# A change to a kernel

A Trainium2 kernel in raw Bass. Each change is traced through the code before it is run; then its result is given, and at the end why.

## The inputs

From the reference program:

~~~python
kernel_name = 'mk_pixart_resid_d2_seqx_r4_68aa6a'
~~~

The reference program's inputs, by name, type and shape:

~~~text
x: float32 [16, 256, 256]
cond_1024: float32 [16, 256]
ctx_1024: float32 [16, 256, 256]
L0_xcond_W: float32 [256, 256]
L0_xcond_U: float32 [256, 256]
L0_ffn_Win: float32 [256, 64]
L0_ffn_bin_: float32 [64]
L0_ffn_W1: float32 [64, 16]
L0_ffn_b1: float32 [64, 16]
L0_ffn_W2: float32 [64, 16]
L0_ffn_b2: float32 [64]
L0_ffn_Wout: float32 [64, 256]
L0_ffn_bout: float32 [256]
L1_xcond_attn1_wq: float32 [256, 1024]
L1_xcond_attn1_wk: float32 [256, 1024]
L1_xcond_attn1_wv: float32 [256, 1024]
L1_xcond_attn1_wo: float32 [1024, 256]
L1_xcond_attn1_bo: float32 [256]
L1_xcond_attn2_wq: float32 [256, 1024]
L1_xcond_attn2_wk: float32 [256, 1024]
L1_xcond_attn2_wv: float32 [256, 1024]
L1_xcond_attn2_wo: float32 [1024, 256]
L1_xcond_attn2_bo: float32 [256]
L1_xcond_ff_w1: float32 [256, 2048]
L1_xcond_ff_b1: float32 [2048]
L1_xcond_ff_w2: float32 [1024, 256]
L1_xcond_ff_b2: float32 [256]
L1_xcond_norm1_w: float32 [256, 512]
L1_xcond_norm1_b: float32 [512]
L1_xcond_norm2_w: float32 [256, 512]
L1_xcond_norm2_b: float32 [512]
L1_xcond_norm3_w: float32 [256, 512]
L1_xcond_norm3_b: float32 [512]
L1_ffn_router_w: float32 [8, 256]
L1_ffn_wg: float32 [8, 256, 1024]
L1_ffn_wu: float32 [8, 256, 1024]
L1_ffn_wd: float32 [8, 1024, 256]
~~~

## The kernel

This version passes the check below. Parts that the changes do not touch are left out, as marked.

~~~python
from contextlib import ExitStack, contextmanager
import concourse.bass as bass
from concourse import mybir
ALU = mybir.AluOpType
ACT = mybir.ActivationFunctionType
AX = mybir.AxisListType
F32 = mybir.dt.float32
F32R = mybir.dt.float32r
U32 = mybir.dt.uint32
BF16 = mybir.dt.bfloat16
P = 128
class Tally:
# ... lines 13 to 22 left out
    before = [(t, t.base, t.n) for t in tallies]
# ... lines 24 to 32 left out
def build(nc, x_in, cond_in, ctx_in, L0W, L0U, Win, bin_, W1, b1, W2, b2, Wout, bout,
          wq1, wk1, wv1, wo1, bo1, wq2, wk2, wv2, wo2, bo2, ffw1, ffb1, ffw2, ffb2,
          n1w, n1b, n2w, n2b, n3w, n3b, router_w, wg, wu, wd, out):
    B, S, D = x_in.shape
    DK = D // P
    BT = S // P
    GB = 2
    G = B // GB
    GT = GB * BT
# ... lines 42 to 45 left out
    DI = wq1.shape[1]
    DH = 64
    HP = DI // P
# ... lines 49 to 54 left out
    EH = CAP // 2
# ... lines 56 to 61 left out
    CUTS = 2 * HP + NF
# ... lines 63 to 65 left out
    with ExitStack() as ctx:
# ... lines 67 to 70 left out
        bank = [ctx.enter_context(nc.psum_tensor(f"bank{i}", [P, 512], F32)) for i in range(8)]
        attn = sb("attn", [P, NT * D])
        parts = sb("parts", [P, 30208], F32R)
# ... lines 74 to 79 left out
        ctx_nat = sb("ctx_nat", [P, GT, D])
# ... lines 81 to 194 left out
        cbuf = [ctx_nat, xgs[1]]
# ... lines 196 to 201 left out
        raw = [t[:, :, :].rearrange("p t d -> p (t d)") for t in (xg, z, hat, ctx_nat)]
# ... lines 203 to 208 left out
        def raw_sources(i):
            if i < 2 * HP:
                a, cols = i // HP, slice(i % HP * P, (i % HP + 1) * P)
                return wq_t[a][:, :, cols], wk_t[a][:, :, cols]
            f = i - 2 * HP
# ... lines 214 to 248 left out
        def turned_ctx(act, g, k):
            act.wait_ge(ctx_turned, DK * g + k + 1)
            act.activation(ctxT[:, k, :], bank[6][:, :], ACT.Copy).then_inc(ctx_saved, 1)
        def turn_tiles(pe, src, k, b):
            for t in range(GT):
                last = pe.transpose(bank[b][:, t * P:(t + 1) * P], src[:, t, k * P:(k + 1) * P], ident[:, :])
            return last
        def turn_ctx(pe, g, k):
# ... lines 257 to 260 left out
            turn_tiles(pe, ctx_nat, k, 6).then_inc(ctx_turned, 1)
        def front_sp(sp):
# ... lines 263 to 267 left out
            sp.dma_start(ctx_nat[:, :, :], ctx_tiles[:, 0:GT, :]).then_inc(ctx_loaded[0], 16)
# ... lines 269 to 298 left out
            for g in range(G):
                if g + 2 <= G:
# ... lines 301 to 303 left out
                    else:
                        sp.dma_start(ctx_nat[:, :, :], ctx_tiles[:, 0:GT, :]).then_inc(ctxB_loaded, 16)
# ... lines 306 to 361 left out
        def front_act(act):
            def turned(g):
                act.wait_ge(tr_done, 2 * (g + 1))
                act.activation(nT[:, 1, :], bank[1][:, :], ACT.Copy).then_inc(hT_saved, 1)
            def tile_hi(i):
# ... lines 367 to 369 left out
                act.activation(cut_parts(i)[0], raw_tile[i % RT], ACT.Copy).then_inc(cut_hi, 1)
            def piece_hi(j):
                act.wait_ge(raw_in[j % 4], 16 * (j // 4 + 1))
                act.activation(pieces[j][1], staged[j], ACT.Copy).then_inc(raw_hi, 1)
            def exps(k):
                for c in range(PAIRS):
                    act.wait_ge(shifted, PAIRS * k + c + 1)
                    act.activation(attn_pair(k, c), attn_pair(k, c), ACT.Exp).then_inc(exps_ready, 1)
            turned(0)
            for g in range(G):
# ... lines 380 to 388 left out
                for b in range(GB):
                    act.wait_ge(s_done, GB * g + b + 1)
                    act.activation(attn[:, (GT * g + b * DK) * D:(GT * g + (b + 1) * DK) * D], bank[4 + b][:, :],
                                   ACT.Copy).then_inc(s_saved, 1)
                for i in cuts_of[g]:
                    tile_hi(i)
            for k in range(DK):
                turned_ctx(act, 0, k)
                exps(k)
# ... lines 398 to 564 left out
        ctx_cut = sem("ctx_cut")
# ... lines 566 to 596 left out
        v_done = sem("v_done")
        v_ready = sem("v_ready")
# ... lines 599 to 602 left out
        probs_ready = sem("probs_ready")
        pT_done = sem("pT_done")
        pT_saved = sem("pT_saved")
        o_done = sem("o_done")
        o_hi_ready = sem("o_hi_ready")
        o_ready = sem("o_ready")
# ... lines 609 to 616 left out
        x3_normed = sem("x3_normed")
        x3_turned = sem("x3_turned")
        x3T_saved = sem("x3T_saved")
# ... lines 620 to 623 left out
        v_at = [v.rearrange("p (t n) -> p t n", t=BT) for v in cut_b[2:4]]
# ... lines 625 to 630 left out
        relus = [ctx_nat[:, j, :] for j in range(4)]
        RINGS = 4
        gated_p = [[parts_cut[GATED + r // 2 * 2 + i][:, r % 2 * S:(r % 2 + 1) * S] for i in two] for r in range(RINGS)]
        SL = 4 * HP
# ... lines 635 to 646 left out
        def turns_busy(s):
            return s <= 5 or 8 <= s <= 12 or 15 <= s < SL - 2
# ... lines 649 to 754 left out
        with nc.Block() as block:
            @block.sync
            def _(sp):
                def load_tile(n):
# ... lines 759 to 765 left out
                    i = (r // (2 * HP)) * HP + r % HP if r < SL else 2 * HP + (r - SL) % NF
                    sp.dma_start(as_f32(tile_flat[n % NR]), cut_tiles[i]).then_inc(tile_loaded[n % NR], 16)
                def load_ctx(g):
                    sp.dma_start(ctx_nat[:, :, :], ctx_tiles[:, GT * g:GT * (g + 1), :]).then_inc(ctxB_loaded, 16)
# ... lines 770 to 774 left out
                def store_x3n(g):
                    sp.wait_ge(x3_normed, g + 1)
                    sp.dma_start(x3n_tiles[:, GT * g:GT * (g + 1), :], ctx_nat[:, :, :]).then_inc(x3n_stored, 16)
# ... lines 778 to 780 left out
                for g in range(G):
                    for r in range(PER):
# ... lines 783 to 790 left out
                        if r == 13 and g < G - 1:
                            if g:
                                sp.wait_ge(x3n_stored, 16 * g)
                                sp.wait_ge(x3_turned, 2 * g)
# ... lines 795 to 803 left out
            def _(pool):
# ... lines 805 to 817 left out
                def ctx_lo(g):
                    for k in range(DK):
                        pool.wait_ge(ctx_hi, DK * g + k + 1)
                        pool.tensor_tensor(ctx_p[1][:, k, :], ctxT[:, k, :], as_f32(ctx_p[0][:, k, :]),
                                           ALU.subtract).then_inc(ctx_cut, 1)
# ... lines 823 to 845 left out
                def slots(g):
                    x2_apply(g)
                    if g:
                        power(every)
                        pool.wait_ge(x3_stored, 16 * g)
                        pool.wait_ge(x3_normed, g)
# ... lines 852 to 882 left out
            def _(act):
                def hi_ctx(g):
                    for k in range(DK):
                        act.wait_ge(ctx_saved, DK * g + k + 1)
                        act.activation(ctx_p[0][:, k, :], ctxT[:, k, :], ACT.Copy).then_inc(ctx_hi, 1)
                def turned_x1(g, l):
                    act.wait_ge(x1_turned, 2 * g + l + 1)
                    act.activation(nTB[:, :, l * S:(l + 1) * S], bank[7][:, :].rearrange("p (k n) -> p k n", k=DK),
                                   ACT.Copy).then_inc(x1T_saved, 1)
                def turned_x3(g, k, b):
                    act.wait_ge(x3_turned, DK * g + k + 1)
                    act.activation(nT3[:, k, :], bank[b][:, :], ACT.Copy).then_inc(x3T_saved, 1)
# ... lines 895 to 898 left out
                    act.wait_ge(low_ready, g + 1)
                    for j in js:
                        if j >= 4:
                            act.wait_ge(relu_used, INNER * g + j - 3)
                        act.activation(relus[j % 4], lowT, ACT.Relu, scale=small_w[:, 0, j:j + 1],
                                       bias=b1_sb[:, j:j + 1]).then_inc(relu_ready, 1)
                def gelu_of(g, u):
                    if g == 0 and u == 0:
                        act.wait_ge(bias_saved, 1)
                    n, f = UNITS * g + u + 1, u % NF
                    act.wait_ge(unit_done, n)
                    act.activation(gelu[u % 2], bank[up_bank(u)][:, S:2 * S], ACT.Gelu,
                                   bias=ffb1_sb[:, f + NF:f + NF + 1]).then_inc(gelu_ready, 1)
                def gated_hi_of(g, u):
                    act.wait_ge(gated_sum, UNITS * g + u + 1)
                    act.activation(gated_p[u % RINGS][0], bank[up_bank(u)][:, 0:S], ACT.Copy).then_inc(gated_hi, 1)
                def unit(g, u):
                    gelu_of(g, u)
                    gated_hi_of(g, u)
                def lane_hi(n, l, b):
                    act.wait_ge(modulated, n)
                    act.activation(h_p[0][:, :, l * S:(l + 1) * S], bank[b][:, :].rearrange("p (k n) -> p k n", k=DK),
                                   ACT.Copy).then_inc(h_hi_ready, 1)
                def save_qk(g, s):
                    N, b = SL * g + s, qk_bank(s)
                    act.wait_ge(qk_done, N + 1)
                    act.activation(qk_p[N % 2][0][:, 0:S], b[:, 0:S], ACT.Copy, scale=SCALE)
                    act.activation(qk_p[N % 2][0][:, S:2 * S], b[:, S:2 * S], ACT.Copy).then_inc(qk_hi, 1)
                def exps(g, s, u):
                    N = SL * g + s
                    act.wait_ge(negmax_ready, 2 * N + u + 1)
                    for t in range(BT):
                        last = act.activation(probs[N % 2][u][:, t, :], bank[u][:, t * S:(t + 1) * S], ACT.Exp,
                                              bias=nmx[:, u, t:t + 1], accum_out=rsum[:, u, t:t + 1])
                    last.then_inc(exp_ready, 1)
                def save_pT(g, s, u):
                    act.wait_ge(pT_done, 2 * (SL * g + s) + u + 1)
# ... lines 936 to 965 stand in the diff
                        if s in (22, 23):
                            turned_x1(g + 1, s - 22)
                        if s == 24:
                            save_low(g + 1)
                    if s == SL - 1:
                        gated_hi_of(g, 0)
                        gated_hi_of(g, 1)
# ... lines 973 to 979 stand in the diff
                        gelu_of(g, 1)
                    if s == SL - 1:
                        gated_hi_of(g, 2)
                    if g < G - 1:
                        if s in (25, 26):
                            relus_of(g + 1, range(2 * s - 50, 2 * s - 48))
                        if s in (28, 29):
                            relus_of(g + 1, range(s - 24, s - 23))
                def begin(g):
                    save_qk(g, 0)
                    act.wait_ge(v_done, (SL - 1) * g + 1)
                    act.activation(v_at[0][:, :, :], bank[3][:, :].rearrange("p (t n) -> p t n", t=BT),
                                   ACT.Copy).then_inc(v_ready, 1)
                    exps(g, 0, 0)
                    save_qk(g, 1)
# ... lines 995 to 1006 stand in the diff
                                relus_of(g + 1, range(8, 10))
                            if u == 4:
                                relus_of(g + 1, range(10, 12))
                            if 5 <= u < 9:
                                relus_of(g + 1, range(u + 7, u + 8))
                            if u == 10:
                                hi_ctx(g + 1)
                            if u == 13:
                                lane_hi(6 * g + 7, 0, 4)
                piece_hi = front_act(act)
                for l in two:
                    turned_x1(0, l)
                act.wait_ge(setup_small, 16 * SMALL)
                save_low(0)
                relus_of(0, range(INNER))
                hi_ctx(0)
                for j in range(EARLY + 3, len(pieces)):
                    piece_hi(j)
                lane_hi(1, 0, 4)
                begin(0)
                for g in range(G):
                    for s in range(SL):
                        slot(g, s)
                    feed_forward(g, g < G - 1)
                    if g < G - 1:
                        begin(g + 1)
                    else:
                        act.activation(warm[:, 2 * g + 1:2 * g + 2], ones[:, 0:1], ACT.Exp)
                        turned_x3(g, 0, 2)
                        turned_x3(g, 1, 3)
            @block.tensor
            def _(pe):
                def l0_out(g, l):
                    if l == 0:
                        pe.wait_ge(ctx_saved, DK * (g + 1))
                        pe.wait_ge(attn_scaled, DK * (g + 1))
                    elif g:
# ... lines 1044 to 1051 left out
                def turn_x1(g, l):
# ... lines 1053 to 1055 left out
                    turn_one(l, ctx_nat, 7).then_inc(x1_turned, 1)
# ... lines 1057 to 1080 left out
                def turn_normed(g, q):
                    pe.wait_ge(lane_normed, 4 * g + q + 1)
                    turn_lane(lane_of(q), hat, 6 + lane_of(q))
                def turn_first(g, l, b):
                    pe.wait_ge(first_normed, 2 * g + l + 1)
                    turn_lane(l, ctx_nat, b)
# ... lines 1087 to 1095 left out
                def proj_qk(g, s):
                    q = s // HP
# ... lines 1098 to 1107 left out
                def proj_v(m, t, b, o):
                    q, pairs = divmod(m, HP // 2)
                    a, at = q // 2, lane_of(q) * S + t * P
                    for k in range(DK):
                        for n, (i, j) in enumerate(PASSES):
                            last = pe.matmul(bank[b][:, o:o + 2 * P], keys[a][i][:, k, at:at + P],
                                             wv_p[a][j][:, k, pairs * 2 * P:(pairs + 1) * 2 * P],
                                             start=(k == 0 and n == 0), stop=(k == DK - 1 and n == 2))
                    return last
                def scores(g, s):
                    N = SL * g + s
                    for t in range(BT):
                        for n, (i, j) in enumerate(PASSES):
                            for u in two:
                                rows = slice(u * DH, (u + 1) * DH)
                                last = pe.matmul(bank[u][:, t * S:(t + 1) * S], qk_p[N % 2][i][rows, t * P:(t + 1) * P],
                                                 qk_p[N % 2][j][rows, S:2 * S], start=(n == 0), stop=(n == 2))
                                if t == BT - 1 and n == 2:
                                    last.then_inc(scores_done, 1)
                def turn_probs(N):
                    for u in two:
                        for k in range(BT):
                            for t in range(BT):
                                last = pe.transpose(bank[2 + u][:, k * S + t * P:k * S + (t + 1) * P],
                                                    probs[N % 2][u][:, t, k * P:(k + 1) * P], ident[:, :])
                        last.then_inc(pT_done, 1)
                def weigh(s):
                    for k in range(BT):
                        for u in two:
                            o = s % 2 * P + u * DH
                            last = pe.matmul(bank[5][u * DH:(u + 1) * DH, S:2 * S], v_at[s // 2 % 2][:, k, o:o + DH],
                                             pT[u][:, k, :], start=(k == 0), stop=(k == BT - 1))
                    last.then_inc(o_done, 1)
                def attend_out(g, s):
                    q, h = divmod(s, HP)
                    a = q // 2
                    pe.wait_ge(o_ready, SL * g + s + 1)
                    for t in range(BT):
                        for n, (part, w) in enumerate(PASSES):
                            last = pe.matmul(bank[6 + lane_of(q)][:, t * D:(t + 1) * D], o_p[part][:, t * P:(t + 1) * P],
                                             wo_p[a][w][:, h * D:(h + 1) * D], start=(h == 0 and t == 0 and n == 0),
                                             stop=(h == HP - 1 and t == BT - 1 and n == 2), skip_group_check=True)
                    if h == HP - 1:
                        last.then_inc(y_done, 1)
                def h_wait(g, s):
                    q = s // HP
# ... lines 1154 to 1159 stand in the diff
                    if s + 1 < SL:
# ... lines 1161 to 1191 stand in the diff
                        if s in (15, 16):
                            l0_out(g + 1, s - 15)
                        if s in (22, 23):
                            turn_x1(g + 1, s - 22)
                        if s == 24:
                            narrow_low(g + 1)
                        if s == 17:
                            pe.wait_ge(x1_added, 2 * g + 4)
                        if s == 25:
                            pe.wait_ge(low_ready, g + 2)
                    if s == SL - 3:
# ... lines 1203 to 1219 stand in the diff
                    pe.wait_ge(h_ready, 6 * g + 1)
                    proj_qk(g, 0)
                    if g:
                        down(g - 1, UNITS - 1)
                    for t in range(BT):
                        last = proj_v(0, t, 3, t * 2 * P)
                    last.then_inc(v_done, 1)
                    pe.wait_ge(qk_ready, SL * g + 1)
                    scores(g, 0)
# ... lines 1229 to 1235 stand in the diff
                    cols = slice(l * S, (l + 1) * S)
                    for w in (1, 0):
                        for k in range(DK):
                            for n, (i, j) in enumerate(PASSES):
                                last = pe.matmul(bank[up_bank(u)][:, w * S:(w + 1) * S], tile[i][:, w, k, :],
                                                 h_p[j][:, k, cols], start=(k == 0 and n == 0), stop=(k == DK - 1 and n == 2))
                    last.then_inc(unit_done, 1)
                def down(g, u):
                    l, f = divmod(u, NF)
                    pe.wait_ge(gated_ready, UNITS * g + max(u, 1) + 1)
                    for t in range(BT):
                        for n, (i, j) in enumerate(PASSES):
                            last = pe.matmul(bank[6 + l][:, t * D:(t + 1) * D],
                                             gated_p[u % RINGS][i][:, t * P:(t + 1) * P], wff2_p[j][:, f * D:(f + 1) * D],
                                             start=(f == 0 and t == 0 and n == 0),
                                             stop=f == NF - 1 and t == BT - 1 and n == 2, skip_group_check=True)
                    if f == NF - 1:
                        last.then_inc(y_done, 1)
                def feed_forward(g, more):
                    for u in range(3, UNITS):
                        if u == NF:
# ... lines 1257 to 1269 stand in the diff
                    if not more:
                        down(g, UNITS - 1)
                front_pe(pe)
                for l in two:
                    l0_out(0, l)
                embeddings(pe, (0,))
                for l in two:
                    turn_x1(0, l)
                pe.wait_ge(setup_small, 16 * SMALL)
                narrow_low(0)
                embeddings(pe, (1, 2))
                narrow_out(0)
                turn_first(0, 0, 4)
                begin(0)
                for g in range(G):
                    for s in range(SL):
                        slot(g, s)
                    feed_forward(g, g < G - 1)
                    if g < G - 1:
                        begin(g + 1)
                pe.wait_ge(x3_normed, G)
                for k in range(DK):
                    turn_tiles(pe, ctx_nat, k, 2 + k).then_inc(x3_turned, 1)
                pe.wait_ge(x3T_saved, DK * G)
                route(3)
            @block.vector
            def _(dve):
                mine = []
                own, rs, zo = (Tally(mine) for _ in range(3))
                def of(buffer):
                    return lambda t: buffer[:, t, :]
                def stats_of(tiles, src):
                    for t in tiles:
                        dve.bn_stats(stats[:, t, :], src(t)).then_inc(ln_own, 1)
                    dve.wait_ge(ln_own, own.next(len(tiles)))
                    for t in tiles:
                        last = dve.bn_aggr(aggr[:, t, :], stats[:, t, :])
# ... lines 1307 to 1331 left out
                def negmax(N, u):
                    dve.wait_ge(scores_done, 2 * N + u + 1)
                    dve.tensor_reduce(nmx[:, u, :], bank[u][:, :].rearrange("p (t k) -> p t k", t=BT), AX.X, ALU.max,
                                      negate=True).then_inc(negmax_ready, 1)
                def normalise(N, u):
                    dve.wait_ge(exp_ready, 2 * N + u + 1)
                    dve.reciprocal(rrec[:, u, :], rsum[:, u, :]).then_inc(rrec_ready, 1)
                    dve.wait_ge(rrec_ready, 2 * N + u + 1)
                    for t in range(BT):
                        p = probs[N % 2][u][:, t, :]
                        last = dve.tensor_scalar(p, p, rrec[:, u, t:t + 1], None, ALU.mult)
                    last.then_inc(probs_ready, 1)
                def save_pT(N):
                    dve.wait_ge(pT_done, 2 * N + 1)
                    dve.tensor_copy(pT[0][:, :, :], bank[2][:, :].rearrange("p (k q) -> p k q", k=BT)).then_inc(pT_saved, 1)
                def o_lo(N):
                    dve.wait_ge(o_hi_ready, N + 1)
                    dve.tensor_tensor(o_p[1], bank[5][:, S:2 * S], as_f32(o_p[0]), ALU.subtract).then_inc(o_ready, 1)
                def qk_lo(g, s):
                    N, b = SL * g + s, qk_bank(s)
                    dve.wait_ge(qk_hi, N + 1)
                    hi, lo = qk_p[N % 2]
                    dve.scalar_tensor_tensor(lo[:, 0:S], b[:, 0:S], SCALE, as_f32(hi[:, 0:S]), ALU.mult, ALU.subtract)
                    dve.tensor_tensor(lo[:, S:2 * S], b[:, S:2 * S], as_f32(hi[:, S:2 * S]),
                                      ALU.subtract).then_inc(qk_ready, 1)
                def save_logits(g, b):
                    dve.wait_ge(logits_done, g + 1)
                    dve.tensor_copy(logits[:, GT * g:GT * (g + 1), :], bank[b][:, 0:GT * E].rearrange("p (t e) -> p t e", t=GT))
                def attention_added(g, q):
                    l = lane_of(q)
                    if q >= 2:
                        dve.wait_ge(bo2_added, 2 * g + l + 1)
                    elif q == 0:
                        dve.wait_ge(z_started, g + 1)
                    dve.wait_ge(y_done, 6 * g + q + 1)
                    add_lane(l, z, bank[6 + l])
                def attention_stats(q):
                    dve.wait_ge(z_own, zo.now())
                    stats_of(lane_tiles(lane_of(q)), of(z))
                def attention_normed(q):
# ... lines 1372 to 1386 stand in the diff
                    q, j = divmod(s, HP)
# ... lines 1388 to 1402 stand in the diff
                        gated_lo(g, 0)
                        gated_lo(g, 1)
# ... lines 1405 to 1413 stand in the diff
                            if g:
                                x3_stat(0)
                        elif j == 2:
                            lane_lo(6 * g + 2, 1, 7)
                            if g:
                                x3_stat(1)
                        elif j == 3 and g:
                            x3_stat(2)
                            x3_stat(3)
                            x3_aggr()
                        elif j == 4 and g:
                            dve.wait_ge(rstdB_ready, rs.next())
                            x3_apply(0)
                            x3_apply(1)
                        elif j == 5 and g:
                            x3_apply(2)
                            x3_apply(3).then_inc(x3_normed, 1)
                    if g < G - 1:
                        if s in (15, 16):
                            add_x1(g + 1, s - 15)
                        if s in (20, 21):
                            x1_stats(g + 1, s - 20)
                        if s in (21, 22):
                            x1_apply(g + 1, s - 21)
                        if s == 26:
                            narrow(g + 1, range(0, 1))
                        if s == 28:
                            narrow(g + 1, range(1, 2))
                        if s == 29:
                            narrow(g + 1, range(2, 4))
                        if s == 30:
                            narrow(g + 1, range(4, 6))
                    if g == 0 and 1 <= s < DK * PAIRS - 1:
                        scaled(dve, s + 1)
                    if s == SL - 2:
                        gated(g, 0)
                    if s == SL - 1:
                        gated_lo(g, 2)
# ... lines 1452 to 1460 left out
                def x3_apply(t):
                    return dve.tensor_scalar(ctx_nat[:, t, :], z[:, t, :], aggr[:, t, 0:1], rstd[:, t:t + 1],
# ... lines 1463 to 1472 left out
                def x1_apply(g, l):
                    apply_to(lane_tiles(l), of(xgs[g % 2]), of(ctx_nat), x1_normed)
# ... lines 1475 to 1496 left out
                        last.then_inc(relu_used, 1)
                def first_norm(g, l):
                    dve.wait_ge(x2_scaled, 2 * g + l + 1)
                    for t in lane_tiles(l):
                        last = dve.tensor_scalar(ctx_nat[:, t, :], xgs[g % 2][:, t, :], x2_aggr[:, t, 0:1],
                                                 x2_rstd[:, GT + t:GT + t + 1], ALU.subtract, ALU.mult)
                    last.then_inc(first_normed, 1)
                def gated(g, u):
                    f = u % NF
                    dve.wait_ge(gelu_ready, UNITS * g + u + 1)
                    part = bank[up_bank(u)][:, 0:S]
                    dve.scalar_tensor_tensor(part, part, ffb1_sb[:, f:f + 1], gelu[u % 2], ALU.add,
                                             ALU.mult).then_inc(gated_sum, 1)
                def gated_lo(g, u):
                    hi, lo = gated_p[u % RINGS]
                    dve.wait_ge(gated_hi, UNITS * g + u + 1)
                    dve.tensor_tensor(lo, bank[up_bank(u)][:, 0:S], as_f32(hi), ALU.subtract).then_inc(gated_ready, 1)
                def add_x3(g, l):
                    dve.wait_ge(x_taken, 2 * g + l + 1)
                    dve.wait_ge(y_done, 6 * g + 5 + l)
                    add_lane(l, z, bank[6 + l])
                def begin(g):
                    if g:
                        gated(g - 1, UNITS - 1)
                        first_norm(g, 1)
                        gated_lo(g - 1, UNITS - 1)
                    qk_lo(g, 0)
                    negmax(SL * g, 0)
                    negmax(SL * g, 1)
                    if g:
                        add_x3(g - 1, 1)
                        added().then_inc(x3_ready, 1)
                    normalise(SL * g, 0)
                    qk_lo(g, 1)
                    normalise(SL * g, 1)
                    qk_lo(g, 2)
                def feed_forward(g, more):
# ... lines 1534 to 1550 stand in the diff
                    turn_step(g, 3, 4)
# ... lines 1552 to 1557 stand in the diff
                    gated(g, 8)
                    step(14)
                    gated_lo(g, 8)
                    step(15)
                    gated(g, 9)
                    gated_lo(g, 9)
                    gated(g, 10)
                    if more:
                        add_x2(g + 1, 0)
                    gated_lo(g, 10)
                    if more:
                        x2_stats(g + 1, 0)
                    gated(g, 11)
                    add_x3(g, 0)
                    gated_lo(g, 11)
                    if more:
                        add_x2(g + 1, 1)
                        first_norm(g + 1, 0)
                    gated(g, 12)
                    gated_lo(g, 12)
                    if more:
                        x2_stats(g + 1, 1)
                    gated(g, 13)
                    if more:
                        modulate(6 * g + 7, 0, 4, GB * (g + 1))
                    gated_lo(g, 13)
                    gated(g, 14)
                    if more:
                        lane_lo(6 * g + 7, 0, 4)
                    gated_lo(g, 14)
                    if not more:
                        gated(g, 15)
                        gated_lo(g, 15)
                front_dve(dve)
                for l in two:
                    add_x1(0, l)
                for l in two:
# ... lines 1595 to 1625 left out
                apply_to(range(GT), of(z), of(ctx_nat), x3_normed)
                routing_constants(dve)
                save_logits(g, 3)
        with nc.Block() as block:
# ... lines 1630 to 1634 left out
            def _(act):
                act.wait_ge(shifted_lg, 1)
                act.activation(ex, tmp, ACT.Exp).then_inc(exp_lg, 1)
                for j, (_, hi, _) in enumerate(first):
                    act.wait_ge(raw_in[j], 16 * (len(pieces[j::4]) + 1))
                    act.activation(hi, raw[j], ACT.Copy).then_inc(raw_hi, 1)
# ... lines 1641 to 1836 left out
        eo_tile = [hat[:, t, :] if t < GT else ctx_nat[:, t - GT, :] for t in range(ET)]
        GATE, UP = (0, 1, 4), (2, 3, 5)
# ... lines 1839 to 1846 left out
        with nc.Block() as block:
# ... lines 1848 to 1907 left out
            def _(act):
                mine = []
                tu, up, ap_, gl, dn = (Tally(mine) for _ in range(5))
                def hi_xT():
                    act.wait_ge(turned_e, tu.next())
                    for b, o, n in TURN:
                        act.activation(xT_p[0][:, o:o + n], bank[b][:, 0:n], ACT.Copy).then_inc(xT_hi, 1)
                def expert(e, more):
                    for u in range(UPS):
                        f, h, r = u // 2, u % 2, u % RING_U
                        act.wait_ge(up_done, up.next())
# ... lines 1919 to 1921 left out
                        act.activation(act_p[0][:, o:o + EH], bank[UP[r]][:, 0:EH], ACT.Copy).then_inc(act_hi, 1)
                    if more:
                        act.wait_ge(gu_loaded, gl.next(32))
                        for j in range(4):
                            act.activation(piece(gu_p[0], j), piece(raw_gu, j), ACT.Copy).then_inc(gu_hi, 1)
# ... lines 1927 to 1929 left out
                    for t in (1, 3):
                        act.wait_ge(down_done, dn.next(2))
                        act.activation(eo_tile[t], bank[DOWN[t]][:, 0:D], ACT.Copy,
# ... lines 1933 to 1990 left out
            def _(dve):
# ... lines 1992 to 1998 left out
                def expert(e, more):
                    for u in range(UPS):
                        f, h, r = u // 2, u % 2, u % RING_U
                        dve.wait_ge(silu_ready, sl.next())
                        up = bank[UP[r]][:, 0:EH]
                        dve.tensor_tensor(up, up, silu[r], ALU.mult).then_inc(act_product, 1)
                        dve.wait_ge(act_hi, ah.next())
                        o = f * CAP + h * EH
                        dve.tensor_tensor(act_p[1][:, o:o + EH], up, as_f32(act_p[0][:, o:o + EH]),
# ... lines 2008 to 2049 left out
~~~

## The check

Each version is built for the chip and then run in the instruction-level simulator with its race detector on. The run must end, and the outputs must be finite and agree with the reference within bounds. A version can fail by a data race, a semaphore race, a deadlock, NaN or inf, wrong values, a read of memory that it has not written, or a refusal by the build. The simulator fills memory that was never written with NaN and refuses most reads of bytes that still belong to an earlier tile. The race detector takes semaphore waits and drains, with what follows from them, as order. Queue order serves between TensorE's matmuls and transposes, except in the row-tile case below; on another engine it does not order a compute instruction's write after an earlier compute instruction's read, whatever the distance. It also counts as data races, when nothing orders them, two engines on one PSUM bank and 32-partition quadrant, reads included; two matmuls from different row tiles of one tiling mode into one bank and quadrant; and two Pool instructions in which different Q7 cores both read or both write the same 16 partitions, the cores being counted from each operand's start partition. A wait on an engine's compute instruction covers its earlier compute instructions. Most reads of SBUF or PSUM bytes last written under another tensor's name are refused, padding included.

## Change 1, to the kernel above

~~~diff
--- before.py
+++ after.py
@@ -936,30 +936,32 @@
                     act.activation(pT[u][:, :, :], bank[2 + u][:, :].rearrange("p (k q) -> p k q", k=BT),
                                    ACT.Copy).then_inc(pT_saved, 1)
                 def save_v(g, s):
-                    act.wait_ge(v_done, (SL - 1) * g + s + 2)
-                    act.activation(v_at[(s // 2 + 1) % 2][:, s % 2, :], bank[5][:, 0:2 * P], ACT.Copy).then_inc(v_ready, 1)
+                    act.wait_ge(v_done, (SL - 1) * g + s + 1)
+                    act.activation(v_at[(s + 1) // 2 % 2][:, (s + 1) % 2, :], bank[5][:, 0:2 * P], ACT.Copy).then_inc(v_ready, 1)
                 def o_hi(g, s):
                     act.wait_ge(o_done, SL * g + s + 1)
                     act.activation(o_p[0], bank[5][:, S:2 * S], ACT.Copy).then_inc(o_hi_ready, 1)
                 def slot(g, s):
                     q, j = divmod(s, HP)
-                    if turns_busy(s):
-                        save_pT(g, s, 0)
-                    save_pT(g, s, 1)
+                    if s:
+                        if turns_busy(s):
+                            save_pT(g, s - 1, 0)
+                        save_pT(g, s - 1, 1)
                     if s + 1 < SL:
                         exps(g, s + 1, 0)
-                    if s + 2 < SL:
+                    if 0 < s < SL - 1:
                         save_v(g, s)
-                    if s + 1 < SL:
-                        exps(g, s + 1, 1)
+                    if s + 3 < SL:
+                        save_qk(g, s + 3)
                     if q and j == 4:
                         lane_hi(6 * g + 2 + q, lane_of(q - 1), 6 + lane_of(q - 1))
                     if s == 2:
                         lane_hi(6 * g + 2, 1, 7)
-                    if g and s in (6, 7):
-                        turned_x3(g - 1, s - 6, 7)
-                    if s + 3 < SL:
-                        save_qk(g, s + 3)
+                    if s + 1 < SL:
+                        act.wait_ge(probs_ready, 2 * (SL * g + s) + 2)
+                        exps(g, s + 1, 1)
+                    if g and s in (7, 8):
+                        turned_x3(g - 1, s - 7, 7)
                     if g < G - 1:
                         if s in (13, 14):
                             turned_ctx(act, g + 1, s - 13)
@@ -973,7 +975,8 @@
                         if g < G - 1:
                             relus_of(g + 1, range(6, 8))
                         gelu_of(g, 2)
-                    o_hi(g, s)
+                    if s:
+                        o_hi(g, s - 1)
                     if s == SL - 2:
                         act.activation(warm[:, 2 * g:2 * g + 1], ones[:, 0:1], ACT.Gelu)
                         gelu_of(g, 0)
@@ -995,12 +998,15 @@
                     exps(g, 0, 1)
                     save_qk(g, 2)
                 def feed_forward(g, more):
+                    save_pT(g, SL - 1, 1)
                     for u in range(3, UNITS):
                         gelu_of(g, u)
+                        if u == 3:
+                            o_hi(g, SL - 1)
                         if u == UNITS - 1 and more:
                             act.activation(warm[:, 2 * g + 1:2 * g + 2], ones[:, 0:1], ACT.Exp)
                         gated_hi_of(g, u)
-                        if u == 5:
+                        if u == 6:
                             lane_hi(6 * g + 6, 1, 7)
                         if more:
                             if u == 3:
@@ -1154,6 +1160,11 @@
                     pe.wait_ge(h_ready, 6 * g + (1 + q if q < 2 else q + 1))
                     if q == 2:
                         pe.wait_ge(ctx_cut, DK * (g + 1))
+                def value_product(g, s, latest):
+                    N = SL * g + s
+                    pe.wait_ge(pT_saved, 2 * N + 2)
+                    pe.wait_ge(v_ready, (SL - 1) * g + 1 + latest)
+                    weigh(s)
                 def slot(g, s):
                     N = SL * g + s
                     q, j = divmod(s, HP)
@@ -1161,31 +1172,17 @@
                         pe.wait_ge(qk_ready, N + 2)
                         pe.wait_ge(exp_ready, 2 * N + 2)
                         scores(g, s + 1)
-                    pe.wait_ge(probs_ready, 2 * N + 2)
-                    if s == 0:
-                        pe.wait_ge(v_ready, (SL - 1) * g + 1)
-                    turn_probs(N)
-                    if q and j == 3:
-                        turn_normed(g, q - 1)
-                    if s == 1:
-                        turn_first(g, 1, 7)
-                    if g and s == 6:
-                        pe.wait_ge(x3_normed, g)
-                        turn_tiles(pe, ctx_nat, 0, 7).then_inc(x3_turned, 1)
-                    if g and s == 7:
-                        pe.wait_ge(x3T_saved, DK * (g - 1) + 1)
-                        turn_tiles(pe, ctx_nat, 1, 7).then_inc(x3_turned, 1)
-                    if 0 < s < SL - 2:
-                        pe.wait_ge(o_ready, N)
-                        m = s // 2 + 1
-                        if m == HP:
-                            pe.wait_ge(ctx_cut, DK * (g + 1))
-                        proj_v(m, s % 2, 5, 0).then_inc(v_done, 1)
                     if s + 3 < SL:
                         pe.wait_ge(qk_ready, N + 3)
                         if (s + 3) % HP == 0:
                             h_wait(g, s + 3)
                         proj_qk(g, s + 3)
+                    if 0 < s < SL - 1:
+                        pe.wait_ge(o_ready, N - 1)
+                        m = (s + 1) // 2
+                        if m == HP:
+                            pe.wait_ge(ctx_cut, DK * (g + 1))
+                        proj_v(m, (s + 1) % 2, 5, 0).then_inc(v_done, 1)
                     if g < G - 1:
                         if s in (13, 14):
                             turn_ctx(pe, g + 1, s - 13)
@@ -1203,17 +1200,28 @@
                         pe.wait_ge(qk_ready, N + 3)
                         pe.wait_ge(h_ready, 6 * g + 5)
                         up(g, 0)
+                    if s == SL - 2:
+                        up(g, 1)
                     if s == SL - 1:
                         pe.wait_ge(exp_ready, 2 * SL * (g + 1))
                         up(g, 2)
+                    if s > 1:
+                        attend_out(g, s - 2)
                     if s:
-                        attend_out(g, s - 1)
-                    pe.wait_ge(pT_saved, 2 * N + 2)
-                    pe.wait_ge(v_ready, (SL - 1) * g + min(s, SL - 3) + 2)
-                    weigh(s)
-                    if s == SL - 2:
-                        up(g, 1)
+                        value_product(g, s - 1, min(s, SL - 2))
+                    pe.wait_ge(probs_ready, 2 * N + 2)
+                    turn_probs(N)
+                    if q and j == 3:
+                        turn_normed(g, q - 1)
+                    if s == 1:
+                        turn_first(g, 1, 7)
+                    if g and s == 6:
+                        pe.wait_ge(x3_normed, g)
+                        turn_tiles(pe, ctx_nat, 0, 7).then_inc(x3_turned, 1)
                     if g and s == 7:
+                        pe.wait_ge(x3T_saved, DK * (g - 1) + 1)
+                        turn_tiles(pe, ctx_nat, 1, 7).then_inc(x3_turned, 1)
+                    if g and s == 8:
                         pe.wait_ge(x3T_saved, DK * g)
                         route(7)
                 def begin(g):
@@ -1229,7 +1237,6 @@
                     proj_qk(g, 1)
                     proj_qk(g, 2)
                     pe.wait_ge(x2_scaled, 2 * g + 2)
-                    proj_v(1, 0, 5, 0).then_inc(v_done, 1)
                 def up(g, u):
                     tile = tile_in(PER * g + SL + u)
                     l = u // NF
@@ -1257,13 +1264,16 @@
                             pe.wait_ge(h_ready, 6 * g + 6)
                         up(g, u)
                         if u == 3:
+                            value_product(g, SL - 1, SL - 2)
+                            attend_out(g, SL - 2)
+                        if u == 4:
                             attend_out(g, SL - 1)
                         if more and u == 10:
                             narrow_out(g + 1)
                         if more and u == 13:
                             turn_first(g + 1, 0, 4)
                         down(g, u - 3)
-                        if u == 5:
+                        if u == 6:
                             turn_normed(g, 3)
                     down(g, UNITS - 3)
                     down(g, UNITS - 2)
@@ -1372,15 +1382,15 @@
                     apply_to(lane_tiles(lane_of(q)), of(z), of(hat), lane_normed)
                 def turn_step(g, q, j):
                     l = lane_of(q)
-                    if j == 0:
+                    if j == 1:
                         attention_added(g, q)
-                    elif j == 1:
+                    elif j == 2:
                         attention_stats(q)
-                    elif j == 2:
+                    elif j == 3:
                         attention_normed(q)
-                    elif j == 3:
+                    elif j == 4:
                         modulate(6 * g + 3 + q, 1 + q // 2, 6 + l, GB * g + l)
-                    elif j == 4:
+                    elif j == 5:
                         lane_lo(6 * g + 3 + q, l, 6 + l)
                 def slot(g, s):
                     N = SL * g + s
@@ -1388,15 +1398,18 @@
                     more = g < G - 1
                     if s + 1 < SL:
                         negmax(N + 1, 0)
-                    if not turns_busy(s):
-                        save_pT(N)
+                        negmax(N + 1, 1)
+                    if s and not turns_busy(s):
+                        save_pT(N - 1)
+                    if q and j in (3, 4):
+                        turn_step(g, q - 1, j)
+                    if s:
+                        normalise(N, 1)
                     if s + 1 < SL:
-                        negmax(N + 1, 1)
                         normalise(N + 1, 0)
-                        normalise(N + 1, 1)
                     if s + 3 < SL:
                         qk_lo(g, s + 3)
-                    if g and s == 8:
+                    if g and s == 9:
                         save_logits(g - 1, 7)
                     if s == SL - 1:
                         gated(g, 1)
@@ -1405,9 +1418,13 @@
                         if more:
                             narrow(g + 1, range(6, 7))
                         gated(g, 2)
-                    o_lo(N)
+                    if s:
+                        o_lo(N - 1)
                     if q:
-                        turn_step(g, q - 1, j)
+                        if j in (1, 2):
+                            turn_step(g, q - 1, j)
+                        elif j == 4:
+                            turn_step(g, q - 1, 5)
                     else:
                         if j == 1:
                             modulate(6 * g + 2, 0, 7, GB * g + 1)
@@ -1534,17 +1551,18 @@
                     def step(j):
                         if more:
                             narrow(g + 1, range(j, j + 1))
+                    save_pT(SL * g + SL - 1)
                     gated(g, 3)
-                    attention_added(g, 3)
+                    o_lo(SL * g + SL - 1)
                     gated_lo(g, 3)
-                    attention_stats(3)
                     gated(g, 4)
                     step(8)
+                    attention_added(g, 3)
+                    gated_lo(g, 4)
+                    attention_stats(3)
+                    gated(g, 5)
+                    step(9)
                     attention_normed(3)
-                    gated_lo(g, 4)
-                    step(9)
-                    gated(g, 5)
-                    turn_step(g, 3, 3)
                     gated_lo(g, 5)
                     step(10)
                     gated(g, 6)
@@ -1552,6 +1570,7 @@
                     gated_lo(g, 6)
                     step(11)
                     gated(g, 7)
+                    turn_step(g, 3, 5)
                     step(12)
                     gated_lo(g, 7)
                     step(13)
~~~

### Trace

1. Hunks, in order.
- ACT `save_v`, `slot`: v for slot s is `v_done` count s+1; `save_pT` and `o_hi` handle s-1; `exps(s+1, 1)` moves last behind a new `probs_ready` wait; `turned_x3` goes to slots 7, 8. Among others it touches banks 0-3, 5, 7, `pT`, `o_p`, `v_at`, `rsum`.
- ACT `feed_forward`: `save_pT(SL-1, 1)` first, `o_hi(SL-1)` at u 3, `lane_hi` at u 6.
- PE `value_product` added; `slot` reordered: scores, qk, v, ups, `attend_out(s-2)`, weigh s-1, then `turn_probs(N)`. The `v_ready` wait at s=0 goes.
- PE `begin` loses `proj_v(1, 0)`; `feed_forward` gains `value_product(SL-1)`, `attend_out(SL-2)` at u 3 and `attend_out(SL-1)` at u 4; `turn_normed` at u 6.
- DVE: `turn_step` shifted, both negmaxes first, `normalise(N, 1)` delayed, `save_pT(N-1)`, `o_lo(N-1)`, `save_logits` at 9; `feed_forward` order changed.

2. Sizes. The shape of `x` gives S=256 and BT=2, and `HP = DI // P` and `SL = 4 * HP` give HP=8, SL=32.

3. v counts. `begin` gives one `v_done`. Slots 1..30 give m=(s+1)//2, t=(s+1)%2: s=1 is (1,0), s=2 is (1,1), s=30 is (15,1). That is 31 = SL-1 per g. `save_v` waits s+1 and writes `v_at[(s+1)//2 % 2][:, (s+1)%2]`, matching. `weigh(s-1)` waits `1 + latest`: 2 at s=1, 31 at s=30 and s=31. The wait covers this slot's bank 5 read by ACT, so PE does not write bank 5 beside it. At s=30 it reads pair 14, already saved. Closed.

4. Is `v_at` overwritten too early? `save_v` at s=3 writes pair 2 into `v_at[0]`, last read by `weigh(1)` in PE slot 2. It waits for `proj_v` of slot 3, which follows that weigh on PE. The Trainium skill on TensorE states that matmuls complete in program order. Closed.

5. Removed `v_ready` wait at s=0: `turn_probs` writes bank 3, which ACT reads for `v_at[0]`. The remaining wait `probs_ready, 2N+2` comes from `normalise(.,1)`, which waits `exp_ready`, incremented by `exps(g, 0, 1)` after the v activation on ACT. That chain orders it.

6. `rsum`, `rrec`, `nmx`. `exps(s+1, 1)` overwrites `rsum[:, 1]`; negmax(N+1,1) now precedes normalise(N,1), so the old chain is gone, but `act.wait_ge(probs_ready, 2 * (SL * g + s) + 2)` replaces it. `rrec[:, 1]` is rewritten after `exp_ready 2N+2`, whose exps waited for the previous normalise. For u=0, negmax(N+1,0) follows normalise(N,0) on DVE and is waited for by exps. `nmx` is rewritten after `scores_done`, and scores waited for `exp_ready 2N+2`. Counts run 2N+2, then 2N+3, in order. No cycle appears: normalise(N,1) itself waits only for exps from the slot before, and the negmaxes ahead of it on DVE wait for scores that PE issues behind the same `exp_ready` 2N+2.

7. `pT` and banks 2, 3. Index 0..30 is saved in slots 1..31 with the same `turns_busy(s)` test on both engines; slot 31 is not busy, so DVE takes u=0. Index 31 is saved by ACT u=1 and DVE u=0 in `feed_forward`. `turn_probs(N)` follows `pT_saved, 2(N-1)+2`. `pT` is rewritten after `pT_done` of a turn issued behind the previous weigh. Closed.

8. Bank 5 between slots. `proj_v` in slot s waits `o_ready, N-1`, so o_lo(N-2) has read the bank. At s=31 there is no `proj_v`, but `attend_out(29)` waits `o_ready` SL*g+30, the same bound. Closed.

9. `o_p` in slots. It has one hi and one lo buffer: `act.activation(o_p[0], ...)`, with no index on s. In slot s PE issues `attend_out(g, s - 2)`, which reads `o_p`, and then `weigh(s-1)`, whose `o_done` admits `o_hi(s-1)`. Thus the overwrite follows the read. For s=10, attend 8 reads, weigh 9 increments, and ACT writes 9. Closed for slots 2..31.

10. The same in `feed_forward`, u=3. PE issues `up(g, 3)`, `value_product(g, SL - 1, SL - 2)`, then `attend_out(g, SL - 2)`. The order is reversed: weigh(31) comes before attend_out(30).
- Bank 5 first: does weigh(31) overwrite o of 30 before o_lo(30)? Its wait `pT_saved, 2N+2` includes DVE's `save_pT(SL*g+31)`, which is issued after o_lo(30) at the end of slot 31. The bank is safe.
- `o_p[0]`: ACT runs `gelu_of(g, 3)`, waiting `unit_done` of up 3, then `o_hi(g, SL - 1)`, waiting `o_done` SL*g+32. That is weigh(31)'s increment. It then writes `o_p[0]`. The twelve... count: BT=2 times three PASSES gives six matmuls of attend_out(30), reading `o_p[part][:, ...]`, all after that increment on PE.
- Does anything make ACT wait for them? Between `save_pT(g, 31, 1)` and o_hi, ACT waits only `pT_done`, `unit_done` of unit 3 and `o_done`; all are incremented by PE instructions earlier than attend_out(30). `gated_hi_of(g, 3)` comes after the write. Nothing orders the pair.
- DVE: `o_lo(31)` waits only `o_hi_ready` and writes `o_p[1]`, which attend_out(30) reads as its low part. It is likewise unordered.
This is an unordered SBUF write against a TensorE read, in g=0 already.

11. Would something stop the run before this? PE slot 31: attend_out(29) needs o_lo(29) of slot 30; weigh(30) needs the slot-31 saves, whose `pT_done` came in slot 30. DVE `gated(g, 1)` needs gelu 1 from ACT slot 30, served by up 1 now in PE slot 30. ACT slot 31 waits `gated_sum` 2, given by DVE before its o_lo. At u=3, attend_out(30) finds `o_ready` at 31 already. No cycle.

12. Lane steps. y of lane q-1 ends with attend_out(8q-1) in slot 8q+1; `attention_added` is at j=1. Stats j=2 and norm j=3 precede PE's `turn_normed` at j=3; modulate and lane_lo at j=4 keep `h_ready` in the slots before s=13, 21, 29. Bank 7 logits: route at 8, `save_logits` at 9 ahead of o_lo of index 8, which attend_out(8) in slot 10 awaits. Closed. In the feed-forward, y_done for q=3 comes at u=4 and `attention_added` follows gated 4. Closed.

13. `up_bank` is left out. Up 1 moved before the weigh in slot 30, and up 3 now precedes the last `pT_saved` wait; neither can be decided from printed lines. `down` waiting for at least two units fits up 1 in bank 6, freed before slot 29. The verdict does not need it.

14. Weighing. The order of weigh(31) and attend_out(30) at u=3 leaves `o_p` without protection on every schedule, since the detector takes order from semaphore waits and drains, with what follows from them, and none of these orders the pair. Timing might also give wrong sums, but the missing order is what is met first. The forecast is a data race on `o_p` between ACT (and DVE) writes and the matmuls of `attend_out(g, SL - 2)`.

Verdict before the run: it fails with a data race (chance of passing: 4 in 100).

### Result

The version failed with a data race.

~~~text
RaceCondition: Single-core race (core 0)
WRITE(parts) without proper synchronization with prior op READ(parts) which is PE instruction #1925, but this WRITE is only synchronized with PE instructions through #1923.
Prior Instruction I-9795 :  PE Matmult out=[dt.float32@bank7_set:[[512, 128], [1, 256]]] in=[dt.float32r@parts_set+15872:[[30208, 128], [1, 256]], dt.float32r@parts_set+29696:[[30208, 128], [1, 128]]] start_tensor_calc=False stop_tensor_calc=False tile_size=(128, 128) tile_position=(0, 0) 
Current Instruction I-2579 : ACT Activation wait:S[o_done]>=32 out=[dt.float32r@parts_set+29696:[[30208, 128], [1, 256]]] in=[dt.float32@bank5_set+256:[[512, 128], [1, 256]], 0, 1, 0] func=ActivationFunctionType.Copy  update:S[o_hi_ready]++1
~~~

## Trying a fix

Step 10 found it. `parts` at +29696 is `o_p[0]`; the bank 7 matmul #1925 belongs to `attend_out(g, SL - 2)`, while the ACT write's `o_done` >= 32 covers PE only through #1923. The read must precede `weigh(31)`, as in the slots; this also protects `o_p[1]`.

~~~diff
--- before.py
+++ after.py
@@ -1265,6 +1265,6 @@
                         up(g, u)
                         if u == 3:
+                            attend_out(g, SL - 2)
                             value_product(g, SL - 1, SL - 2)
-                            attend_out(g, SL - 2)
                         if u == 4:
                             attend_out(g, SL - 1)
~~~

The last increment of `weigh(31)` now follows all six reads of `o_p`, so `o_done` 32 orders `o_hi` and, through it, `o_lo`. `attend_out(30)` needs `o_ready` 31, given at the end of DVE slot 31, before any unit 3 work, so no cycle appears. Counts stay equal. The run reached `o_hi` after unit 3 in g=0, which speaks for the moved ups. Later lane steps and g=1, with left-out lines, remain the risk. Chance of passing: 82 in 100.

The patched version passed the check.

The pass confirms that reading `o_p` for index 30 before the weigh of 31 closes the race; it was not run on a chip. The swap cures the fault and adds no wait. It gives up only issuing that weigh ahead of six matmuls. In the forecast, "before any unit 3 work" holds on DVE only: PE's `up(g, 3)` does not wait for `o_ready`. Nor is that increment quite the end of DVE slot 31, since `gated_lo(g, 2)` still follows `o_lo` there. The slots already have the right order.

## Why change 1 failed

The deciding rule is in the check and in the message: a write must be ordered after another engine's earlier read by a wait or a drain, or by what follows from them, and a wait on PE covers only instructions up to the incrementing one. Before the change, `attend_out(g, s - 1)` preceded `weigh(s)` in every slot from 1 on, the last included, so `o_done` covered the reads of `o_p`.

On a chip the engines meet only through semaphores, as the Trainium skill's overview states, so ACT could overwrite `o_p[0]` under the unfinished matmuls. The hazard is real; how often it would strike is not run.

The trace in hindsight. The forecast of the trace was right. Step 10 decided it: "weigh(31) comes before attend_out(30)", with `o_hi` waiting only for that weigh.

The `o_done` count in the message bears out SL=32 from step 2. The patched version passes, which in the simulator settles the doubt of step 13 on `up_bank` and the rest of the pipeline shift. The DVE write of `o_p[1]`, also named in step 10, is ordered by the same swap, since `o_lo(31)` waits for `o_hi_ready`, which follows the weigh; its race is likely, not run.

Step 13's claim that bank 6 was "freed before slot 29" and its fit of `up_bank` rested on left-out lines or inference. Step 1 says that `exps(s+1, 1)` "moves last", but `turned_x3` and `o_hi(g, s - 1)` still follow it in the slot; the verdict does not turn on this.

To carry over. When a pipeline is deepened by a stage, check in the tail after the loop, too, that the reader of a single buffer is issued before the instruction whose semaphore lets another engine refill that buffer, or that the refill is ordered after that reader by another wait.
